# A change to a kernel

A Trainium2 kernel in Tile for eight cores. Each change is traced through the code before it is run; then its result is given, and at the end why.

## The inputs

From the reference program:

~~~python
kernel_name = 'mk_adaln_d1_jaxref_r4_281666'
~~~

The reference program's inputs, by name, type and shape, before any split over the cores:

~~~text
L0_attn_x: bfloat16 [1, 4096, 256]
L0_attn_Wq: bfloat16 [256, 256]
L0_attn_bq: bfloat16 [256]
L0_attn_Wk: bfloat16 [2, 256, 256]
L0_attn_bk: bfloat16 [2, 256]
L0_attn_Wv: bfloat16 [2, 256, 256]
L0_attn_bv: bfloat16 [2, 256]
L0_attn_Wo: bfloat16 [256, 256]
L0_attn_bo: bfloat16 [256]
L0_attn_ln_g: bfloat16 [256]
L0_attn_ln_b: bfloat16 [256]
L0_ffn_gate_w: bfloat16 [256, 8]
L0_ffn_bias: bfloat16 [8]
L0_ffn_up_w: bfloat16 [8, 256, 1024]
L0_ffn_up_b: bfloat16 [8, 1024]
L0_ffn_down_w: bfloat16 [8, 1024, 256]
L0_ffn_down_b: bfloat16 [8, 256]
L0_ffn_sw_up: bfloat16 [256, 1024]
L0_ffn_sb_up: bfloat16 [1024]
L0_ffn_sw_down: bfloat16 [1024, 256]
L0_ffn_sb_down: bfloat16 [256]
L0_c: bfloat16 [1, 256]
L0_wmod: bfloat16 [256, 1536]
~~~

## The kernel

This version passes the check below.

~~~python
import concourse.bass as bass
from concourse import mybir
from concourse.libnrt import PhysicalAddress, get_dma_mask_from_physical, logical_to_physical_core_id
F32 = mybir.dt.float32
BF = mybir.dt.bfloat16
I32 = mybir.dt.int32
U32 = mybir.dt.uint32
ACT = mybir.ActivationFunctionType
ALU = mybir.AluOpType
AX = mybir.AxisListType
ET = mybir.EngineType
GROUPS = [list(range(8))]
def input_shard_spec():
    return {"L0_attn_x": (None, ("core_a", "core_b", "hbm"), None)}
def kernel(tc, ins, outs):
    nc = tc.nc
    with (
        tc.sbuf_pool(name="sb", bufs=1) as sb,
        tc.sbuf_pool(name="wk", bufs=2) as wk,
        tc.psum_pool(name="ps", bufs=2) as ps,
        tc.manual_schedule(engines={ET.PE, ET.Activation, ET.DVE, ET.Pool}),
    ):
        _body(tc, nc, ins, outs[0], sb, wk, ps)
def _body(tc, nc, I, out, sb, wk, ps):
    V, S, G, P = nc.vector, nc.scalar, nc.gpsimd, nc.tensor
    def T(shape, dt, name):
        return sb.tile(shape, dt, name=name)
    def PS(tag, name, dt=F32):
        return ps.tile([128, 512 if dt == F32 else 1024], dt, name=name, tag=tag, bufs=4 if tag == "v" else 2)
    def MM(o, l, r, start=True, stop=True, **k):
        return P.matmul(o, lhsT=l, rhs=r, start=start, stop=stop, **k)
    cc_ = T([128, 2], BF, "ccol")
    nc.scalar.dma_start(out=cc_[:], in_=I["L0_c"].rearrange("o (k p) -> p (o k)", p=128), allow_slow_non_contiguous=True)
    x = T([128, 4, 256], BF, "x")
    nc.sync.dma_start(out=x[:], in_=I["L0_attn_x"][0].rearrange("(p t) c -> p t c", t=4))
    W = T([128, 6, 2, 256], BF, "W")
    nc.sync.dma_start(out=W[:, 0:2], in_=I["L0_attn_Wk"].rearrange("j (k p) c -> p j k c", p=128))
    wmod = T([128, 2, 1536], BF, "wmod")
    wmv = I["L0_wmod"].rearrange("(k p) n -> p k n", p=128)
    nc.sync.dma_start(out=wmod[:, :, 0:768], in_=wmv[:, :, 0:768])
    nc.sync.dma_start(out=W[:, 2:4], in_=I["L0_attn_Wv"].rearrange("j (k p) c -> p j k c", p=128))
    nc.sync.dma_start(out=W[:, 5], in_=I["L0_attn_Wo"].rearrange("(k p) c -> p k c", p=128))
    nc.sync.dma_start(out=W[:, 4], in_=I["L0_attn_Wq"].rearrange("(k p) c -> p k c", p=128))
    nc.sync.dma_start(out=wmod[:, :, 768:1536], in_=wmv[:, :, 768:1536])
    swu = T([128, 2, 1024], BF, "swu")
    nc.sync.dma_start(out=swu[:], in_=I["L0_ffn_sw_up"].rearrange("(k p) n -> p k n", p=128))
    swd = T([128, 8, 256], BF, "swd")
    nc.sync.dma_start(out=swd[:], in_=I["L0_ffn_sw_down"].rearrange("(k p) n -> p k n", p=128))
    gw = T([128, 2, 8], BF, "gw")
    nc.sync.dma_start(out=gw[:], in_=I["L0_ffn_gate_w"].rearrange("(k p) e -> p k e", p=128))
    gbr = T([128, 8], BF, "gbr")
    nc.sync.dma_start(out=gbr[:], in_=I["L0_ffn_bias"].rearrange("(o c) -> o c", o=1).to_broadcast([128, 8]))
    rows = T([72, 128], BF, "rows")
    nc.sync.dma_start(out=rows[0:64, :], in_=I["L0_ffn_up_b"].rearrange("e (a b) -> (e a) b", b=128))
    nc.sync.dma_start(out=rows[64:72, :], in_=I["L0_ffn_sb_up"].rearrange("(a b) -> a b", b=128))
    db = T([9, 256], BF, "db")
    nc.sync.dma_start(out=db[0:8, :], in_=I["L0_ffn_down_b"][:, :])
    nc.sync.dma_start(out=db[8:9, :], in_=I["L0_ffn_sb_down"].rearrange("(o c) -> o c", o=1))
    wuA = T([128, 8, 2, 1024], BF, "wuA")
    wdA = T([128, 8, 8, 256], BF, "wdA")
    E1 = 4
    def load_up(e):
        nc.sync.dma_start(out=wuA[:, e], in_=I["L0_ffn_up_w"][e].rearrange("(k p) n -> p k n", p=128))
    def load_down(e):
        nc.sync.dma_start(out=wdA[:, e], in_=I["L0_ffn_down_w"][e].rearrange("(k p) n -> p k n", p=128))
    vecs = T([128, 6], BF, "vecs")
    nc.sync.dma_start(out=vecs[:, 2:4], in_=I["L0_attn_ln_b"].rearrange("(k p) -> p k", p=128), allow_slow_non_contiguous=True)
    nc.sync.dma_start(out=vecs[:, 4:6], in_=I["L0_attn_bo"].rearrange("(k p) -> p k", p=128), allow_slow_non_contiguous=True)
    for e in range(E1):
        load_up(e)
    ones = T([128, 128], BF, "ones")
    G.memset(ones[:], 1.0)
    bq5 = T([128, 1280], BF, "bq5")
    V.memset(bq5[:, 0:512], 0.0)
    V.memset(bq5[:, 512:1280], 0.0)
    e0 = T([128, 128], BF, "e0")
    G.memset(e0[:], 0.0)
    G.memset(e0[0:1, :], 1.0)
    G.dma_start(out=bq5[0:1, 0:512], in_=I["L0_attn_bk"].rearrange("(o j) c -> o (j c)", o=1))
    id16 = T([128, 128], BF, "id16")
    G.affine_select(out=id16[:], in_=ones[:], pattern=[[-1, 128]], compare_op=ALU.is_equal, fill=0.0, base=0, channel_multiplier=1)
    epsc = T([128, 1], F32, "epsc")
    G.memset(epsc[:], 1e-5)
    half = T([128, 1], F32, "half")
    G.memset(half[:], 0.5)
    mhalf = T([128, 2], F32, "mhalf")
    G.memset(mhalf[:], -0.5)
    G.dma_start(out=bq5[0:1, 512:1024], in_=I["L0_attn_bv"].rearrange("(o j) c -> o (j c)", o=1))
    G.dma_start(out=vecs[:, 0:2], in_=I["L0_attn_ln_g"].rearrange("(k p) -> p k", p=128), allow_slow_non_contiguous=True)
    def warm(n, tag="s"):
        pwarm = PS(tag, "pwarm")
        for _ in range(n):
            MM(pwarm[:].rearrange("p (a b) -> p a b", b=128), ones[:], ones[:].unsqueeze(1).to_broadcast([128, 4, 128]))
    warm(7)
    sc = T([128, 2], BF, "sc")
    S.activation(sc[:], cc_[:], ACT.Silu)
    scf = T([128, 2], F32, "scf")
    st1 = T([128, 4, 6], F32, "st1")
    ag1 = T([128, 4, 2], F32, "ag1")
    ve1 = T([128, 4], F32, "ve1")
    rs1 = T([128, 4], F32, "rs1")
    xn = T([128, 4, 256], BF, "xn")
    for h in (0, 2):
        for t in (h, h + 1):
            V.bn_stats(st1[:, t], x[:, t])
        for t in (h, h + 1):
            V.bn_aggr(ag1[:, t], st1[:, t])
        V.tensor_scalar(ve1[:, h:h + 2], ag1[:, h:h + 2, 1], 1e-5, None, ALU.add)
        G.tensor_tensor(rs1[:, h:h + 2], ve1[:, h:h + 2], mhalf[:], ALU.pow)
    WT = T([128, 2, 4, 256], BF, "WT")
    WqT = T([128, 2, 256], BF, "WqT")
    WoT = T([128, 2, 256], BF, "WoT")
    def wprep(j, src, tag="v"):
        pw = PS(tag, "pw")
        pw3 = pw[:].rearrange("p (a b) -> p a b", b=256)
        for ch in range(2):
            for dh in range(2):
                o = pw3[:, ch, dh * 128:(dh + 1) * 128]
                dg = (ch == dh) and j < 5
                MM(o, src[:, dh, ch * 128:(ch + 1) * 128], id16[:], start=True, stop=not dg)
                if dg:
                    MM(o, id16[:], id16[:], start=False, stop=True)
        return pw3
    pks = [PS("v", "pk") for _ in range(2)]
    for t in range(2):
        MM(pks[t][:], e0[:], bq5[:, 0:512], start=True, stop=False)
    for j in range(2):
        S.copy(WT[:, :, j], wprep(j, W[:, j]))
    mod = T([128, 12], F32, "mod")
    pm = PS("k", "pm")
    def modcols(lo, hi):
        for i in range(lo, hi):
            for k in range(2):
                MM(pm[:, i:i + 1], wmod[:, k, i * 128:(i + 1) * 128], sc[:, k:k + 1], start=(k == 0), stop=(k == 1))
    modcols(0, 6)
    S.copy(mod[:, 0:2], pm[:, 0:2])
    S.activation(mod[:, 2:4], pm[:, 2:4], ACT.Identity, bias=1.0)
    S.copy(mod[:, 4:6], pm[:, 4:6])
    gg = T([128, 2], F32, "gg")
    gsg = T([128, 2], F32, "gsg")
    gmg = T([128, 2], F32, "gmg")
    G.tensor_scalar(gsg[:], mod[:, 4:6], 0.0, 2.0, ALU.is_ge, ALU.mult)
    G.tensor_scalar(gsg[:], gsg[:], 1.0, None, ALU.subtract)
    G.tensor_tensor(gmg[:], mod[:, 4:6], gsg[:], ALU.mult)
    G.tensor_scalar(gmg[:], gmg[:], 0.25, None, ALU.max)
    G.tensor_tensor(gg[:], gmg[:], gsg[:], ALU.mult)
    G.dma_start(out=bq5[0:1, 1024:1280], in_=I["L0_attn_bq"].rearrange("(o c) -> o c", o=1))
    for t in range(4):
        V.tensor_scalar(xn[:, t], x[:, t], ag1[:, t, 0:1], rs1[:, t:t + 1], ALU.subtract, ALU.mult)
    hT = T([128, 2, 512], BF, "hT")
    phs = [PS("s", "ph", BF) for _ in range(2)]
    for h in range(2):
        for k in range(2):
            for t in (2 * h, 2 * h + 1):
                P.transpose(phs[k][:, t * 128:(t + 1) * 128], xn[:, t, k * 128:(k + 1) * 128], id16[:])
        if h == 0:
            for t in (2, 3):
                pk = PS("v", "pk")
                pks.append(pk)
                MM(pk[:], e0[:], bq5[:, 0:512], start=True, stop=False)
        cs = slice(h * 256, (h + 1) * 256)
        S.activation(hT[:, 0, cs], phs[0][:, cs], ACT.Identity, bias=mod[:, 0:1], scale=mod[:, 2:3])
        V.tensor_scalar(hT[:, 1, cs], phs[1][:, cs], mod[:, 3:4], mod[:, 1:2], ALU.mult, ALU.add)
    kk = T([128, 4, 512], BF, "kk")
    vv = T([128, 4, 512], BF, "vv")
    ss = T([128, 4, 32], F32, "ss")
    rss = T([128, 4, 32], F32, "rss")
    nk = T([128, 4, 32], F32, "nk")
    rk = T([128, 4, 32], F32, "rk")
    qr = T([128, 4, 256], BF, "qr")
    q5 = T([128, 4, 256], BF, "q5")
    qs = T([128, 4, 256], BF, "qs")
    qh = T([128, 4, 256], BF, "qh")
    kr = [wk.tile([128, 512], BF, name="kr", tag="kr", bufs=4) for _ in range(4)]
    sq = [wk.tile([128, 512], BF, name="sq", tag="sq", bufs=4) for _ in range(4)]
    def h16(ap):
        return ap.rearrange("p (a b) -> p a b", b=16)
    def qf(tl, h):
        return tl[:, 2 * h:2 * h + 2].rearrange("p a b -> p (a b)")
    def projx(pp, t, rhs, last=True):
        for k in range(2):
            MM(pp, hT[:, k, t * 128:(t + 1) * 128], rhs[k], start=False, stop=(last and k == 1))
    krhs = [WT[:, k, 0:2].rearrange("p a b -> p (a b)") for k in range(2)]
    vrhs = [WT[:, k, 2:4].rearrange("p a b -> p (a b)") for k in range(2)]
    ws5 = T([128, 2, 256], BF, "ws5")
    for t in range(4):
        projx(pks[t][:], t, krhs)
        S.activation(kr[t][:], pks[t][:], ACT.Silu)
    for k in range(2):
        V.tensor_scalar(ws5[:, k], W[:, 5, k], gg[:, k:k + 1], None, ALU.mult)
    lnf = T([128, 2], F32, "lnf")
    V.tensor_copy(lnf[:], vecs[:, 0:2])
    pw3q = wprep(4, W[:, 4], "s")
    S.copy(WqT[:], pw3q)
    pw3v = [wprep(2, W[:, 2], "k"), wprep(3, W[:, 3], "k")]
    S.copy(WT[:, :, 2], pw3v[0])
    S.copy(WT[:, :, 3], pw3v[1])
    pw3o = wprep(5, ws5, "s")
    def kadd(t):
        V.tensor_scalar(kk[:, t], kr[t][:], 0.5, None, ALU.add)
    def ksq(t, e):
        e.tensor_tensor(sq[t][:], kk[:, t], kk[:, t], ALU.mult)
    def kred(t):
        V.tensor_reduce(ss[:, t], h16(sq[t][:]), AX.X, ALU.add)
    kadd(0)
    ksq(0, G)
    kadd(1)
    ksq(1, V)
    kred(1)
    kadd(2)
    mask = T([128, 8, 16], BF, "mask")
    mtmp = T([128, 8, 16], BF, "mtmp")
    G.affine_select(out=mtmp[:], in_=ones[:].rearrange("p (a b) -> p a b", b=16), pattern=[[-16, 8], [0, 16]], compare_op=ALU.is_ge, fill=0.0, base=0, channel_multiplier=1)
    ksq(2, G)
    kadd(3)
    ksq(3, V)
    kred(0)
    kred(3)
    kred(2)
    V.reciprocal(rss[:], ss[:])
    G.affine_select(out=mask[:], in_=mtmp[:], pattern=[[16, 8], [0, 16]], compare_op=ALU.is_ge, fill=0.0, base=15, channel_multiplier=-1)
    pqs = []
    for h in range(2):
        pq = PS("k", "pq") if h == 0 else PS("s", "pq")
        pqs.append(pq)
        for t in range(2):
            o = pq[:, t * 256:(t + 1) * 256]
            for k in range(2):
                MM(o, hT[:, k, (2 * h + t) * 128:(2 * h + t + 1) * 128], WqT[:, k], start=(k == 0), stop=False)
            MM(o, e0[:], bq5[:, 1024:1280], start=False, stop=True)
        S.activation(qf(qr, h), pq[:], ACT.Silu)
    dmy = T([128, 1], F32, "dmy")
    S.activation(dmy[:], epsc[:], ACT.Sqrt)
    S.activation(nk[:], ss[:], ACT.Sqrt)
    pvs = []
    for t in (3, 0, 1, 2):
        pv = PS("v", "pv")
        MM(pv[:], e0[:], bq5[:, 512:1024], start=True, stop=False)
        projx(pv[:], t, vrhs)
        pvs.append(pv)
    pvs = pvs[1:] + pvs[:1]
    pm2 = PS("k", "pm2")
    for i in range(6, 10):
        for k in range(2):
            MM(pm2[:, i:i + 1], wmod[:, k, i * 128:(i + 1) * 128], sc[:, k:k + 1], start=(k == 0), stop=(k == 1))
    pub = PS("k", "pub", BF)
    P.transpose(pub[:, 0:72], rows[:], id16[0:72, 0:72])
    ub = T([128, 72], F32, "ub")
    for h in range(2):
        V.tensor_scalar(qf(q5, h), qf(qr, h), 0.5, None, ALU.add)
    m01 = T([128, 2], F32, "m01")
    V.tensor_reduce(m01[:, 0:1], mask[:, 0:8:2, 0], AX.X, ALU.add)
    V.tensor_reduce(m01[:, 1:2], mask[:, 1:8:2, 0], AX.X, ALU.add)
    V.scalar_tensor_tensor(rk[:], nk[:], 1e-6, rss[:], ALU.subtract, ALU.mult)
    S.copy(vv[:, 3], pvs[3][:])
    S.copy(mod[:, 6:8], pm2[:, 6:8])
    S.activation(mod[:, 8:10], pm2[:, 8:10], ACT.Identity, bias=1.0)
    S.copy(ub[:], pub[:, 0:72])
    kh3 = T([128, 512], BF, "kh3")
    cent = T([128, 2, 256], BF, "cent")
    cbase = T([128, 256], BF, "cbase")
    G.memset(cbase[:], -1.0 / 256.0)
    for k in range(2):
        G.affine_select(out=cent[:, k], in_=cbase[:], pattern=[[-1, 256]], compare_op=ALU.not_equal, fill=255.0 / 256.0, base=128 * k, channel_multiplier=1)
    lnb = T([128, 2, 128], BF, "lnb")
    bog = T([128, 2], F32, "bog")
    dgb = T([128, 2, 128], BF, "dgb")
    G.tensor_tensor(bog[:], vecs[:, 4:6], gg[:], ALU.mult)
    for k in range(2):
        G.tensor_copy(lnb[:, k], vecs[:, 2 + k:3 + k].to_broadcast([128, 128]))
    G.tensor_tensor(h16(kh3[:]), h16(kk[:, 3]), rk[:, 3].unsqueeze(2).to_broadcast([128, 32, 16]), ALU.mult)
    S.copy(WoT[:], pw3o)
    Wg = T([128, 2, 256], BF, "Wg")
    for k in range(2):
        S.mul(Wg[:, k], pw3o[:, k], lnf[:, k:k + 1])
    pst = PS("s", "pst")
    pst3 = pst[:, 0:128].rearrange("p (g d) -> p g d", d=32)
    def vsc(t):
        V.tensor_tensor(h16(vv[:, t]), h16(pvs[t][:]), rk[:, t].unsqueeze(2).to_broadcast([128, 32, 16]), ALU.mult)
    def states(t):
        for g in range(4):
            for q in range(4):
                c = g * 128 + q * 32
                kt = kh3[:, c:c + 32] if t == 3 else kk[:, t, c:c + 32]
                MM(pst3[32 * q:32 * q + 32, g], vv[:, t, c:c + 32], kt, start=(t == 0 and g == 0), stop=(t == 2), skip_group_check=True)
    for t in range(3):
        vsc(t)
    for t in (0, 1, 3, 2):
        states(t)
    S.activation(qf(qs, 0), qf(q5, 0), ACT.Square)
    S.activation(qf(qs, 1), qf(q5, 1), ACT.Square)
    mskd = T([128, 4, 16], F32, "mskd")
    mine = T([128, 4, 16], BF, "mine")
    V.tensor_scalar(mskd[:], pst3[:, :, 0:16], m01[:, 0:1], None, ALU.mult)
    V.scalar_tensor_tensor(mine[:], pst3[:, :, 16:32], m01[:, 1:2], mskd[:], ALU.mult, ALU.add)
    every = T([128, 8, 64], BF, "every")
    full = T([128, 8, 4, 256], BF, "full")
    with tc.collective(replica_groups=GROUPS, shared_outs=[every[:]], sems=1) as cc:
        (recv,) = cc.sems
        cc.remote_dma_broadcast_einops(every[:], mine[:].rearrange("p g d -> p (g d)"), remote_sem=recv, repeat="R p f -> S p R f")
        cc.wait_inc(recv, 16, acquire=[every[:]])
    V.tensor_copy(wuA[0:1, E1:8, 0, 0], mine[0:1, 0, 0:8 - E1])
    V.tensor_copy(wdA[0:1, :, 0, 0], mine[0:1, 0, 0:8])
    for e in range(E1, 8):
        load_up(e)
    for e in range(8):
        load_down(e)
    ssq = T([128, 4, 16], F32, "ssq")
    rsq = T([128, 4, 16], F32, "rsq")
    nq = T([128, 4, 16], F32, "nq")
    rq = T([128, 4, 16], F32, "rq")
    def q16(tl, h):
        return tl[:, 2 * h:2 * h + 2].rearrange("p t (a b) -> p t a b", b=16)
    for h in range(2):
        V.tensor_reduce(ssq[:, 2 * h:2 * h + 2], q16(qs, h), AX.X, ALU.add)
    V.reciprocal(rsq[:], ssq[:])
    WX = T([128, 2, 512], BF, "WX")
    pc = PS("k", "pc")
    pc3 = pc[:].rearrange("p (a b) -> p a b", b=256)
    for m in range(2):
        for k in range(2):
            MM(pc3[:, m], cent[:, k, m * 128:(m + 1) * 128], Wg[:, k], start=(k == 0), stop=(k == 1))
    S.copy(WX[:, :, 0:256], pc3)
    pcg = PS("k", "pcg")
    for k in range(2):
        G.tensor_scalar(dgb[:, k], id16[:], bog[:, k:k + 1], None, ALU.mult)
    for o in range(2):
        for k in range(2):
            MM(pcg[:, o * 128:(o + 1) * 128], lnb[:, k], WoT[:, k, o * 128:(o + 1) * 128], start=(k == 0), stop=False)
        MM(pcg[:, o * 128:(o + 1) * 128], ones[:], dgb[:, o], start=False, stop=True)
    warm(4, "k")
    cga = T([128, 256], F32, "cga")
    S.copy(cga[:], pcg[:, 0:256])
    S.activation(nq[:], ssq[:], ACT.Sqrt)
    V.scalar_tensor_tensor(rq[:], nq[:], 1e-6, rsq[:], ALU.subtract, ALU.mult)
    def qhat(h, e):
        e.tensor_tensor(q16(qh, h), q16(q5, h), rq[:, 2 * h:2 * h + 2].unsqueeze(3).to_broadcast([128, 2, 16, 16]), ALU.mult)
    for k in range(2):
        G.tensor_copy(WX[:, k, 256:512], cent[:, k])
    qhat(0, V)
    qhat(1, G)
    xc = T([128, 4, 256], F32, "xc")
    for t in range(4):
        G.tensor_tensor(xc[:, t], x[:, t], cga[:], ALU.add)
    scb = T([128, 2, 128], BF, "scb")
    iota8 = T([128, 8], F32, "iota8")
    kc = T([128, 9], F32, "kc")
    w9b = T([128, 4, 9], BF, "w9b")
    on8 = T([128, 8], F32, "on8")
    G.iota(iota8[:], pattern=[[1, 8]], base=0, channel_multiplier=0, allow_small_or_imprecise_dtypes=True)
    G.iota(kc[:], pattern=[[1, 9]], base=1, channel_multiplier=0, allow_small_or_imprecise_dtypes=True)
    G.memset(w9b[:], 1.0)
    G.memset(on8[:], 1.0)
    for k in range(2):
        G.tensor_copy(scb[:, k], sc[:, k:k + 1].to_broadcast([128, 128]))
    pss = PS("s", "pss")
    for r in range(8):
        MM(pss[:, 0:64], id16[:], every[:, r], start=(r == 0), stop=(r == 7))
    s0 = T([128, 32], F32, "s0")
    sp = T([128, 2, 16], F32, "sp")
    V.tensor_scalar(s0[:], pss[:, 0:32], 1.0 / (4096.0 * 4096.0), None, ALU.mult)
    V.tensor_tensor(sp[:].rearrange("p a b -> p (a b)"), s0[:], pss[:, 32:64], ALU.mult)
    ST = T([128, 2, 8, 16], BF, "ST")
    for a in range(2):
        V.tensor_tensor(ST[:, a], mask[:], sp[:, a].unsqueeze(1).to_broadcast([128, 8, 16]), ALU.mult)
    qT = T([128, 4, 2, 128], BF, "qT")
    for h in range(2):
        pqt = PS("k", "pqt", BF)
        for t in range(2):
            for a in range(2):
                P.transpose(pqt[:, (2 * t + a) * 128:(2 * t + a + 1) * 128], qh[:, 2 * h + t, a * 128:(a + 1) * 128], id16[:])
        (S.copy if h == 0 else V.tensor_copy)(qT[:, 2 * h:2 * h + 2].rearrange("p t a b -> p (t a b)"), pqt[:, 0:512])
    MS = T([128, 2, 512], BF, "MS")
    for a in range(2):
        pms = PS("s", "pms")
        MM(pms[:], ST[:, a].rearrange("p a b -> p (a b)"), WX[:, a])
        for lo in (256, 0):
            (S.copy if a == 0 else V.tensor_copy)(MS[:, a, lo:lo + 256], pms[:, lo:lo + 256])
    x1 = T([128, 4, 256], F32, "x1")
    va = T([128, 4, 2], F32, "va")
    stv = T([128, 6], F32, "stv")
    sdA = T([128, 4], F32, "sdA")
    rsA = T([128, 4], F32, "rsA")
    st2 = T([128, 4, 6], F32, "st2")
    ag2 = T([128, 4, 2], F32, "ag2")
    sdB = T([128, 4], F32, "sdB")
    rsB = T([128, 4], F32, "rsB")
    nbB = T([128, 4], F32, "nbB")
    xn2 = T([128, 4, 256], BF, "xn2")
    h2T = T([128, 2, 512], BF, "h2T")
    junk = T([128, 256], BF, "junk")
    pys = []
    for t in range(4):
        py = PS("v", "py")
        for lo in (256, 0):
            for a in range(2):
                MM(py[:, lo:lo + 256], qT[:, t, a], MS[:, a, lo:lo + 256], start=(a == 0), stop=(a == 1))
        pys.append(py)
        if t == 1:
            V.bn_stats(stv[:], py[:, 256:512])
            V.bn_aggr(va[:, t], stv[:])
        else:
            S.activation(junk[:], py[:, 256:512], ACT.Square, scale=0.0625, accum_out=va[:, t, 1:2])
        if t % 2 == 1:
            S.activation(sdA[:, t - 1:t + 1], va[:, t - 1:t + 1, 1], ACT.Sqrt, bias=epsc[:])
    def x1stat(t):
        V.scalar_tensor_tensor(x1[:, t], pys[t][:, 0:256], rsA[:, t:t + 1], xc[:, t], ALU.mult, ALU.add)
    def h2tr(h, ph):
        for k in range(2):
            for t in range(2):
                P.transpose(ph[k][:, t * 128:(t + 1) * 128], xn2[:, 2 * h + t, k * 128:(k + 1) * 128], id16[:])
    def h2ev(h, k, ph, e):
        o, i = h2T[:, k, h * 256:(h + 1) * 256], ph[k][:, 0:256]
        if e is S:
            S.activation(o, i, ACT.Identity, bias=mod[:, 6 + k:7 + k], scale=mod[:, 8 + k:9 + k])
        else:
            V.tensor_scalar(o, i, mod[:, 8 + k:9 + k], mod[:, 6 + k:7 + k], ALU.mult, ALU.add)
    warm(6, "s")
    V.reciprocal(rsA[:, 0:2], sdA[:, 0:2])
    x1stat(0)
    x1stat(1)
    V.bn_stats(st2[:, 0], x1[:, 0])
    V.bn_stats(st2[:, 1], x1[:, 1])
    V.bn_aggr(ag2[:, 0], st2[:, 0])
    V.reciprocal(rsA[:, 2:4], sdA[:, 2:4])
    V.bn_aggr(ag2[:, 1], st2[:, 1])
    x1stat(2)
    S.activation(sdB[:, 0:2], ag2[:, 0:2, 1], ACT.Sqrt, bias=epsc[:])
    V.reciprocal(rsB[:, 0:2], sdB[:, 0:2])
    x1stat(3)
    V.scalar_tensor_tensor(nbB[:, 0:2], ag2[:, 0:2, 0], -1.0, rsB[:, 0:2], ALU.mult, ALU.mult)
    V.bn_stats(st2[:, 2], x1[:, 2])
    for t in range(2):
        S.activation(xn2[:, t], x1[:, t], ACT.Identity, bias=nbB[:, t:t + 1], scale=rsB[:, t:t + 1])
    V.bn_stats(st2[:, 3], x1[:, 3])
    for t in (2, 3):
        V.bn_aggr(ag2[:, t], st2[:, t])
    S.activation(sdB[:, 2:4], ag2[:, 2:4, 1], ACT.Sqrt, bias=epsc[:])
    pwx = PS("k", "pwx")
    for t in range(2):
        for _ in range(2):
            MM(pwx[:].rearrange("p (a b) -> p a b", b=256), ones[:], xn2[:, t].unsqueeze(1).to_broadcast([128, 2, 256]))
    ph0 = [PS("s", "ph2", BF), PS("s", "ph2", BF)]
    h2tr(0, ph0)
    h2ev(0, 0, ph0, S)
    V.reciprocal(rsB[:, 2:4], sdB[:, 2:4])
    for t in (2, 3):
        V.tensor_scalar(xn2[:, t], x1[:, t], ag2[:, t, 0:1], rsB[:, t:t + 1], ALU.subtract, ALU.mult)
    h2ev(0, 1, ph0, V)
    ph1 = [PS("k", "ph2", BF), PS("k", "ph2", BF)]
    h2tr(1, ph1)
    h2ev(1, 0, ph1, S)
    S.activation(dmy[:], epsc[:], ACT.Gelu)
    h2ev(1, 1, ph1, V)
    pz = PS("s", "pz")
    for t in range(4):
        for k in range(2):
            MM(pz[:, t * 8:t * 8 + 8], h2T[:, k, t * 128:(t + 1) * 128], gw[:, k], start=(k == 0), stop=(k == 1))
    zz = T([128, 4, 8], F32, "zz")
    V.tensor_tensor(zz[:], pz[:, 0:32].rearrange("p (a b) -> p a b", b=8), gbr[:].unsqueeze(1).to_broadcast([128, 4, 8]), ALU.add)
    th = T([128, 4, 8], F32, "th")
    S.activation(th[:], zz[:], ACT.Tanh, scale=0.5)
    sg = T([128, 4, 8], F32, "sg")
    V.tensor_scalar(sg[:], th[:], 0.5, 0.5, ALU.mult, ALU.add)
    m8 = T([128, 4, 8], F32, "m8")
    i8 = T([128, 4, 8], U32, "i8")
    for t in range(4):
        V.max(m8[:, t], sg[:, t])
    for t in range(4):
        V.max_index(i8[:, t], m8[:, t], sg[:, t])
    fi = T([128, 4, 2], F32, "fi")
    V.tensor_copy(fi[:], i8[:, :, 0:2])
    oh = T([128, 2, 4, 8], F32, "oh")
    for s in range(2):
        V.tensor_tensor(oh[:, s], iota8[:].unsqueeze(1).to_broadcast([128, 4, 8]), fi[:, :, s:s + 1].to_broadcast([128, 4, 8]), ALU.is_equal)
    msk = T([128, 4, 8], BF, "msk")
    V.tensor_tensor(msk[:], oh[:, 0], oh[:, 1], ALU.add)
    pcnt = PS("s", "pcnt")
    pgb = PS("k", "pgb")
    ha = T([128, 8, 512], BF, "ha")
    def up(w, m, bias):
        pu = PS("v", "pu")
        for k in range(2):
            MM(pu[:], w(k, m), h2T[:, k], start=(k == 0), stop=(k == 1))
        S.activation(ha[:, m], pu[:], ACT.Gelu, bias=bias[:, m:m + 1])
    def swup(k, m):
        return swu[:, k, m * 128:(m + 1) * 128]
    def swdn(m):
        return swd[:, m]
    def down(D, w, m, last=True):
        for t in range(4):
            MM(D[t // 2][:, (t % 2) * 256:(t % 2) * 256 + 256], ha[:, m, t * 128:(t + 1) * 128], w(m), start=(m == 0 and t % 2 == 0), stop=(m == 7 and last), skip_group_check=True)
    for m in range(6):
        up(swup, m, ub[:, 64:72])
    for k in range(2):
        MM(pgb[:, 0:256], scb[:, k], wmod[:, k, 1280:1536], start=(k == 0), stop=(k == 1))
    for t in range(4):
        MM(pcnt[:, 0:8], ones[:], msk[:, t], start=(t == 0), stop=(t == 3))
    av = T([128, 8], F32, "av")
    V.tensor_scalar(av[:], pcnt[:, 0:8], 0.0, None, ALU.is_gt)
    cum = T([128, 8], F32, "cum")
    V.tensor_tensor_scan(cum[:], on8[:], av[:], 0.0, ALU.mult, ALU.add)
    tv = T([128, 8], F32, "tv")
    V.tensor_tensor(tv[:], av[:], cum[:], ALU.mult)
    V.tensor_copy(kc[:, 8:9], cum[:, 7:8])
    eq = T([128, 9, 8], F32, "eq")
    V.tensor_tensor(eq[:], tv[:].unsqueeze(1).to_broadcast([128, 9, 8]), kc[:].unsqueeze(2).to_broadcast([128, 9, 8]), ALU.is_equal)
    li = T([128, 9, 8], F32, "li")
    V.tensor_tensor(li[:], eq[:], iota8[:].unsqueeze(1).to_broadcast([128, 9, 8]), ALU.mult)
    meta = T([128, 10], I32, "meta")
    lf = T([128, 9], F32, "lf")
    V.tensor_reduce(lf[:], li[:], AX.X, ALU.add)
    V.tensor_copy(meta[:, 0:9], lf[:])
    V.tensor_copy(meta[:, 9:10], cum[:, 7:8])
    den = T([128, 4, 1], F32, "den")
    V.tensor_tensor(den[:], m8[:, :, 0:1], m8[:, :, 1:2], ALU.add)
    V.tensor_scalar(den[:], den[:], 1e-6, None, ALU.add)
    V.reciprocal(den[:], den[:])
    ws = T([128, 4, 8], F32, "ws")
    V.tensor_tensor(ws[:], sg[:], den[:].to_broadcast([128, 4, 8]), ALU.mult)
    w8 = T([128, 4, 8], F32, "w8")
    V.tensor_tensor(w8[:], ws[:], msk[:], ALU.mult)
    V.tensor_copy(w9b[:, :, 0:8], w8[:])
    ubt = T([128, 8, 8, 8], F32, "ubt")
    V.tensor_tensor(ubt[:], eq[:, 0:8].unsqueeze(2).to_broadcast([128, 8, 8, 8]), ub[:, 0:64].rearrange("p (e m) -> p m e", m=8).unsqueeze(1).to_broadcast([128, 8, 8, 8]), ALU.mult)
    ubs = T([128, 8, 8], F32, "ubs")
    V.tensor_reduce(ubs[:], ubt[:], AX.X, ALU.add)
    wst = T([128, 4, 9, 8], F32, "wst")
    V.tensor_tensor(wst[:], eq[:].unsqueeze(1).to_broadcast([128, 4, 9, 8]), w8[:].unsqueeze(2).to_broadcast([128, 4, 9, 8]), ALU.mult)
    wsel = T([128, 4, 9], F32, "wsel")
    V.tensor_reduce(wsel[:], wst[:], AX.X, ALU.add)
    why = "the list holds expert indices 0..7"
    def pick(k):
        r = nc.values_load(meta[0:1, k:k + 1], engines=[ET.PE], min_val=0, max_val=7, skip_runtime_bounds_check_because=why)
        def u(kk_, m):
            return wuA[:, bass.ds(r, 1), kk_, m * 128:(m + 1) * 128].rearrange("p o c -> p (o c)")
        def d(m):
            return wdA[:, bass.ds(r, 1), m].rearrange("p o c -> p (o c)")
        return u, d
    DS = [PS("k", "DS0"), PS("s", "DS1")]
    for m in range(4):
        down(DS, swdn, m, last=False)
    for m in range(6, 8):
        up(swup, m, ub[:, 64:72])
        down(DS, swdn, m - 2, last=False)
    down(DS, swdn, 6, last=False)
    pw9 = PS("s", "pw9", BF)
    for t in range(4):
        P.transpose(pw9[0:9, t * 128:(t + 1) * 128], w9b[:, t], id16[:])
    w9T = T([9, 512], BF, "w9T")
    V.tensor_copy(w9T[:], pw9[0:9, 0:512])
    down(DS, swdn, 7, last=False)
    for t in range(4):
        MM(DS[t // 2][:, (t % 2) * 256:(t % 2) * 256 + 256], w9T[:, t * 128:(t + 1) * 128], db[:], start=False, stop=True, skip_group_check=True)
    acc = T([128, 4, 256], F32, "acc")
    for h in range(2):
        V.tensor_copy(acc[:, 2 * h:2 * h + 2].rearrange("p a b -> p (a b)"), DS[h][:])
    gb = T([128, 256], F32, "gb")
    gsgn = T([128, 256], F32, "gsgn")
    gmag = T([128, 256], F32, "gmag")
    V.tensor_scalar(gsgn[:], pgb[:, 0:256], 0.0, 2.0, ALU.is_ge, ALU.mult)
    V.tensor_scalar(gsgn[:], gsgn[:], 1.0, None, ALU.subtract)
    V.tensor_tensor(gmag[:], pgb[:, 0:256], gsgn[:], ALU.mult)
    V.scalar_tensor_tensor(gb[:], gmag[:], 0.25, gsgn[:], ALU.max, ALU.mult)
    nact = nc.values_load(meta[0:1, 9:10], min_val=2, max_val=8, skip_runtime_bounds_check_because="two to eight experts are in use")
    u0, d0 = pick(0)
    for m in range(8):
        up(u0, m, ubs[:, 0])
    def step(k, dprev):
        u, d = pick(k)
        D = [PS("k", "D0"), PS("s", "D1")]
        for m in range(8):
            down(D, dprev, m)
            up(u, m, ubs[:, k])
        for t in range(4):
            V.scalar_tensor_tensor(acc[:, t], D[t // 2][:, (t % 2) * 256:(t % 2) * 256 + 256], wsel[:, t, k - 1:k], acc[:, t], ALU.mult, ALU.add)
        return d
    def nest(k, dprev):
        with tc.If(nact > k):
            d = step(k, dprev)
            if k < 7:
                nest(k + 1, d)
    _, dlast = pick(8)
    nest(2, step(1, d0))
    res = full[:, 0]
    ov = out[0].rearrange("(r p t) c -> p r t c", r=8, t=4)
    pds = [None] * 4
    mx = T([128, 4], F32, "mx")
    ag = T([128, 4, 256], F32, "ag")
    def fin_acc(t):
        pd = PS("v", "pd")
        for m in range(8):
            MM(pd[:, 0:256], ha[:, m, t * 128:(t + 1) * 128], dlast(m), start=(m == 0), stop=(m == 7))
        V.scalar_tensor_tensor(acc[:, t], pd[:, 0:256], wsel[:, t, 8:9], acc[:, t], ALU.mult, ALU.add)
        G.tensor_tensor(ag[:, t], acc[:, t], gb[:], ALU.mult)
    def fin_max(t):
        V.tensor_reduce(mx[:, t:t + 1], acc[:, t], AX.X, ALU.max, apply_absolute_value=True)
    def fin_eps(t):
        V.tensor_scalar(mx[:, t:t + 1], mx[:, t:t + 1], 1e-5, None, ALU.add)
    def route(arm):
        rank = arm.logical % 8
        dst = logical_to_physical_core_id(arm.logical - rank, arm.node_id_4)
        return rank, PhysicalAddress.from_phys(dst, node_id=arm.node_id_4), get_dma_mask_from_physical(arm.pa.phys, dst)
    def arrivals(arm):
        me, n = arm.pa.phys, 0
        for r in range(1, 8):
            src = logical_to_physical_core_id(arm.logical + r, arm.node_id_4)
            n += bin(get_dma_mask_from_physical(src, me)).count("1")
        return n
    with tc.collective(replica_groups=GROUPS, shared_outs=[full[:]], sems=8) as cc:
        def send(t):
            for arm in tc.SwitchCoreId([ET.Pool, ET.SP], n=256):
                if arm.logical % 8 == 0:
                    if t == 0:
                        cc.wait_entry_barrier(synchronizes=[full[:]])
                    nc.sync.dma_start(out=ov[:, 0:1, t], in_=full[:, 0:1, t])
                    cc.wait_inc(cc.sems[t], arrivals(arm), acquire=[full[:, 1:8, t]])
                    if t > 0:
                        nc.sync.dma_start(out=ov[:, 1:8, t - 1], in_=full[:, 1:8, t - 1])
                    if t == 3:
                        nc.sync.dma_start(out=ov[:, 1:8, t], in_=full[:, 1:8, t])
                else:
                    rank, pa, mask = route(arm)
                    cc.remote_dma(full[:, rank, t], res[:, t], remote_sem=cc.sems[t], local_sem=cc.sems[4 + t], pid=pa.pnc, routing_id=pa.rid, dma_engine_mask=mask)
                    if t == 3:
                        for u in range(4):
                            cc.wait_inc(cc.sems[4 + u], bin(mask).count("1"), acquire_for_writing=[res[:, u]], block_collective=True)
        def fin_res(t):
            V.reciprocal(mx[:, t:t + 1], mx[:, t:t + 1])
            V.scalar_tensor_tensor(res[:, t], ag[:, t], mx[:, t:t + 1], x1[:, t], ALU.mult, ALU.add)
            send(t)
        fin_acc(0)
        fin_max(0)
        for t in range(1, 4):
            fin_acc(t)
            fin_eps(t - 1)
            fin_max(t)
            fin_res(t - 1)
        fin_eps(3)
        fin_res(3)
~~~

## The check

Each version is built for the chip and then run in the instruction-level simulator with its race detector on. The run must end, and the outputs must be finite and agree with the reference within bounds. A version can fail by a data race, a semaphore race, a deadlock, NaN or inf, wrong values, a read of memory that it has not written, or a refusal by the build. The simulator fills memory that was never written with NaN and refuses most reads of bytes that still belong to an earlier tile. Tile gives a tile its slot at its first write; tiles of one tag take their slots in the order in which the code first writes them, while other ready work may be reordered; a deadlock over slots is found when the kernel is built.

## Change 1, to the kernel above

~~~diff
--- before.py
+++ after.py
@@ -42,6 +42,9 @@
     nc.sync.dma_start(out=W[:, 5], in_=I["L0_attn_Wo"].rearrange("(k p) c -> p k c", p=128))
     nc.sync.dma_start(out=W[:, 4], in_=I["L0_attn_Wq"].rearrange("(k p) c -> p k c", p=128))
     nc.sync.dma_start(out=wmod[:, :, 768:1536], in_=wmv[:, :, 768:1536])
+    vecs = T([128, 6], BF, "vecs")
+    nc.sync.dma_start(out=vecs[:, 2:4], in_=I["L0_attn_ln_b"].rearrange("(k p) -> p k", p=128), allow_slow_non_contiguous=True)
+    nc.sync.dma_start(out=vecs[:, 4:6], in_=I["L0_attn_bo"].rearrange("(k p) -> p k", p=128), allow_slow_non_contiguous=True)
     swu = T([128, 2, 1024], BF, "swu")
     nc.sync.dma_start(out=swu[:], in_=I["L0_ffn_sw_up"].rearrange("(k p) n -> p k n", p=128))
     swd = T([128, 8, 256], BF, "swd")
@@ -58,14 +61,11 @@
     nc.sync.dma_start(out=db[8:9, :], in_=I["L0_ffn_sb_down"].rearrange("(o c) -> o c", o=1))
     wuA = T([128, 8, 2, 1024], BF, "wuA")
     wdA = T([128, 8, 8, 256], BF, "wdA")
-    E1 = 4
+    E1 = 3
     def load_up(e):
         nc.sync.dma_start(out=wuA[:, e], in_=I["L0_ffn_up_w"][e].rearrange("(k p) n -> p k n", p=128))
     def load_down(e):
         nc.sync.dma_start(out=wdA[:, e], in_=I["L0_ffn_down_w"][e].rearrange("(k p) n -> p k n", p=128))
-    vecs = T([128, 6], BF, "vecs")
-    nc.sync.dma_start(out=vecs[:, 2:4], in_=I["L0_attn_ln_b"].rearrange("(k p) -> p k", p=128), allow_slow_non_contiguous=True)
-    nc.sync.dma_start(out=vecs[:, 4:6], in_=I["L0_attn_bo"].rearrange("(k p) -> p k", p=128), allow_slow_non_contiguous=True)
     for e in range(E1):
         load_up(e)
     ones = T([128, 128], BF, "ones")
@@ -478,20 +478,25 @@
     pcnt = PS("s", "pcnt")
     pgb = PS("k", "pgb")
     ha = T([128, 8, 512], BF, "ha")
-    def up(w, m, bias):
+    hs_ = [kk[:, m] for m in range(4)] + [vv[:, m] for m in range(4)]
+    ha_ = [ha[:, m] for m in range(8)]
+    ND = 3
+    def up(w, m, bias, dst=None):
         pu = PS("v", "pu")
         for k in range(2):
             MM(pu[:], w(k, m), h2T[:, k], start=(k == 0), stop=(k == 1))
-        S.activation(ha[:, m], pu[:], ACT.Gelu, bias=bias[:, m:m + 1])
+        S.activation((dst or ha_)[m], pu[:], ACT.Gelu, bias=bias[:, m:m + 1])
     def swup(k, m):
         return swu[:, k, m * 128:(m + 1) * 128]
     def swdn(m):
         return swd[:, m]
-    def down(D, w, m, last=True):
+    def down1(D, w, m, t, src=None, stop=False):
+        MM(D[t // 2][:, (t % 2) * 256:(t % 2) * 256 + 256], (src or ha_)[m][:, t * 128:(t + 1) * 128], w(m), start=(m == 0 and t % 2 == 0), stop=stop, skip_group_check=True)
+    def down(D, w, m, src=None, last=True):
         for t in range(4):
-            MM(D[t // 2][:, (t % 2) * 256:(t % 2) * 256 + 256], ha[:, m, t * 128:(t + 1) * 128], w(m), start=(m == 0 and t % 2 == 0), stop=(m == 7 and last), skip_group_check=True)
+            down1(D, w, m, t, src, stop=(m == 7 and last))
     for m in range(6):
-        up(swup, m, ub[:, 64:72])
+        up(swup, m, ub[:, 64:72], hs_)
     for k in range(2):
         MM(pgb[:, 0:256], scb[:, k], wmod[:, k, 1280:1536], start=(k == 0), stop=(k == 1))
     for t in range(4):
@@ -538,23 +543,18 @@
             return wdA[:, bass.ds(r, 1), m].rearrange("p o c -> p (o c)")
         return u, d
     DS = [PS("k", "DS0"), PS("s", "DS1")]
-    for m in range(4):
-        down(DS, swdn, m, last=False)
-    for m in range(6, 8):
-        up(swup, m, ub[:, 64:72])
-        down(DS, swdn, m - 2, last=False)
-    down(DS, swdn, 6, last=False)
+    up(swup, 6, ub[:, 64:72], hs_)
+    down(DS, swdn, 0, hs_, last=False)
+    up(swup, 7, ub[:, 64:72], hs_)
+    for m in range(1, ND):
+        down(DS, swdn, m, hs_, last=False)
     pw9 = PS("s", "pw9", BF)
     for t in range(4):
         P.transpose(pw9[0:9, t * 128:(t + 1) * 128], w9b[:, t], id16[:])
     w9T = T([9, 512], BF, "w9T")
     V.tensor_copy(w9T[:], pw9[0:9, 0:512])
-    down(DS, swdn, 7, last=False)
-    for t in range(4):
-        MM(DS[t // 2][:, (t % 2) * 256:(t % 2) * 256 + 256], w9T[:, t * 128:(t + 1) * 128], db[:], start=False, stop=True, skip_group_check=True)
     acc = T([128, 4, 256], F32, "acc")
-    for h in range(2):
-        V.tensor_copy(acc[:, 2 * h:2 * h + 2].rearrange("p a b -> p (a b)"), DS[h][:])
+    accb = qs
     gb = T([128, 256], F32, "gb")
     gsgn = T([128, 256], F32, "gsgn")
     gmag = T([128, 256], F32, "gmag")
@@ -566,14 +566,22 @@
     u0, d0 = pick(0)
     for m in range(8):
         up(u0, m, ubs[:, 0])
+        if m == 3:
+            for t in range(4):
+                MM(DS[t // 2][:, (t % 2) * 256:(t % 2) * 256 + 256], w9T[:, t * 128:(t + 1) * 128], db[:], start=False, stop=False, skip_group_check=True)
+    DD = [[PS('v', 'D0'), PS('v', 'D1')], [PS('k', 'D2'), PS('s', 'D3')]]
     def step(k, dprev):
         u, d = pick(k)
-        D = [PS("k", "D0"), PS("s", "D1")]
+        D = DD[k % 2]
         for m in range(8):
             down(D, dprev, m)
             up(u, m, ubs[:, k])
         for t in range(4):
-            V.scalar_tensor_tensor(acc[:, t], D[t // 2][:, (t % 2) * 256:(t % 2) * 256 + 256], wsel[:, t, k - 1:k], acc[:, t], ALU.mult, ALU.add)
+            pd = D[t // 2][:, (t % 2) * 256:(t % 2) * 256 + 256]
+            if k == 1:
+                V.tensor_scalar(acc[:, t], pd, wsel[:, t, 0:1], None, ALU.mult)
+            else:
+                V.scalar_tensor_tensor(acc[:, t], pd, wsel[:, t, k - 1:k], acc[:, t], ALU.mult, ALU.add)
         return d
     def nest(k, dprev):
         with tc.If(nact > k):
@@ -587,14 +595,29 @@
     pds = [None] * 4
     mx = T([128, 4], F32, "mx")
     ag = T([128, 4, 256], F32, "ag")
-    def fin_acc(t):
+    af = acc
+    ORDER = (0, 2, 1, 3)
+    shc = xc
+    for t in ORDER[0:2]:
+        S.copy(accb[:, t], acc[:, t])
+    def fin_shared(t):
+        for m in range(ND, 8):
+            down1(DS, swdn, m, t, hs_)
+    def fin_acc(i):
+        t = ORDER[i]
         pd = PS("v", "pd")
+        sh = DS[t // 2][:, (t % 2) * 256:(t % 2) * 256 + 256]
         for m in range(8):
             MM(pd[:, 0:256], ha[:, m, t * 128:(t + 1) * 128], dlast(m), start=(m == 0), stop=(m == 7))
-        V.scalar_tensor_tensor(acc[:, t], pd[:, 0:256], wsel[:, t, 8:9], acc[:, t], ALU.mult, ALU.add)
-        G.tensor_tensor(ag[:, t], acc[:, t], gb[:], ALU.mult)
+            if m == 3:
+                MM(sh, id16[:], accb[:, t], start=False, stop=True, skip_group_check=True)
+                S.copy(shc[:, t], sh)
+                if i < 2:
+                    S.copy(accb[:, ORDER[i + 2]], acc[:, ORDER[i + 2]])
+        V.scalar_tensor_tensor(af[:, t], pd[:, 0:256], wsel[:, t, 8:9], shc[:, t], ALU.mult, ALU.add)
+        G.tensor_tensor(ag[:, t], af[:, t], gb[:], ALU.mult)
     def fin_max(t):
-        V.tensor_reduce(mx[:, t:t + 1], acc[:, t], AX.X, ALU.max, apply_absolute_value=True)
+        V.tensor_reduce(mx[:, t:t + 1], af[:, t], AX.X, ALU.max, apply_absolute_value=True)
     def fin_eps(t):
         V.tensor_scalar(mx[:, t:t + 1], mx[:, t:t + 1], 1e-5, None, ALU.add)
     def route(arm):
@@ -608,33 +631,37 @@
             n += bin(get_dma_mask_from_physical(src, me)).count("1")
         return n
     with tc.collective(replica_groups=GROUPS, shared_outs=[full[:]], sems=8) as cc:
-        def send(t):
+        def send(i):
+            t = ORDER[i]
             for arm in tc.SwitchCoreId([ET.Pool, ET.SP], n=256):
                 if arm.logical % 8 == 0:
-                    if t == 0:
+                    if i == 0:
                         cc.wait_entry_barrier(synchronizes=[full[:]])
                     nc.sync.dma_start(out=ov[:, 0:1, t], in_=full[:, 0:1, t])
                     cc.wait_inc(cc.sems[t], arrivals(arm), acquire=[full[:, 1:8, t]])
-                    if t > 0:
-                        nc.sync.dma_start(out=ov[:, 1:8, t - 1], in_=full[:, 1:8, t - 1])
-                    if t == 3:
-                        nc.sync.dma_start(out=ov[:, 1:8, t], in_=full[:, 1:8, t])
+                    for u in ([ORDER[i - 1]] if i else []) + ([t] if i == 3 else []):
+                        nc.sync.dma_start(out=ov[:, 1:8, u], in_=full[:, 1:8, u])
                 else:
                     rank, pa, mask = route(arm)
                     cc.remote_dma(full[:, rank, t], res[:, t], remote_sem=cc.sems[t], local_sem=cc.sems[4 + t], pid=pa.pnc, routing_id=pa.rid, dma_engine_mask=mask)
-                    if t == 3:
+                    if i == 3:
                         for u in range(4):
                             cc.wait_inc(cc.sems[4 + u], bin(mask).count("1"), acquire_for_writing=[res[:, u]], block_collective=True)
-        def fin_res(t):
+        def fin_res(i):
+            t = ORDER[i]
             V.reciprocal(mx[:, t:t + 1], mx[:, t:t + 1])
             V.scalar_tensor_tensor(res[:, t], ag[:, t], mx[:, t:t + 1], x1[:, t], ALU.mult, ALU.add)
-            send(t)
+            send(i)
+        fin_shared(ORDER[0])
+        fin_shared(ORDER[1])
         fin_acc(0)
-        fin_max(0)
-        for t in range(1, 4):
-            fin_acc(t)
-            fin_eps(t - 1)
-            fin_max(t)
-            fin_res(t - 1)
-        fin_eps(3)
+        fin_max(ORDER[0])
+        for i in range(1, 4):
+            if i > 1:
+                fin_shared(ORDER[i])
+            fin_acc(i)
+            fin_eps(ORDER[i - 1])
+            fin_max(ORDER[i])
+            fin_res(i - 1)
+        fin_eps(ORDER[3])
         fin_res(3)
~~~

### Trace

1. Hunks in order.
 - `vecs` and two of its loads move earlier on the sync queue; shape is unchanged.
 - `E1` goes 4 to 3, so load ranges and the dummy `wuA` write shift.
 - `up` gains `dst`, `down` splits into `down1`. `hs_` is four slices of `kk` and four of `vv`, taking the shared expert's hidden values. `ND = 3`.
 - Shared downs run for m 0..2 only; the copy of `DS` to `acc` goes; `accb = qs`.
 - Bias matmuls into `DS` move to m == 3 of expert 0.
 - `DD` holds four PSUM tiles (two "v", one "k", one "s"), reused by step parity. Step 1 initialises `acc`.
 - The tail adds `fin_shared`, an identity matmul of `accb` into `DS`, and a copy to `shc = xc`.
 - Token order becomes (0, 2, 1, 3) in compute and sends.

2. `vecs`: do any readers precede a writer? Columns 2:6 are written by sync loads, 0:2 by `G.dma_start(out=vecs[:, 0:2]`. The readers (`lnf`, `bog`, `lnb`) all come later in the code, and the tile is created before all three loads. Nothing changes but time.

3. `E1 = 3`: the early loop loads experts 0, 1, 2. The dummy write is `wuA[0:1, 3:8, 0, 0]` from `mine[0:1, 0, 0:5]`: five elements on each side, and `mine` has 16 there. Then `range(3, 8)` loads the rest. All eight experts are loaded.

4. `hs_`: is `kk` or `vv` still needed when Gelu overwrites it? `kk` is last read by `kh3` and `states`; `vv` by `states`. Those instructions precede the recurrence output `mine`, hence the whole attention output. The slices belong to the same sb tiles, so Tile sees the write after read. Shape `kk[:, m]` is [128, 512] BF, equal to `ha[:, m]`. Ups m 0..5 write `hs_` 0..5, then 6 and 7 before the routed ups. `ha` is first written by `up(u0, m, ...)` for all eight m before step 1 reads it.

5. `DS` sums. `start` is true for m == 0 and even t: t=0 clears `DS[0]`'s bank and t=2 clears `DS[1]`'s. The t=1 and t=3 matmuls find clear bits and overwrite their own columns. By the Trainium skill's PSUM page, that is the allowed form for groups in disjoint columns. m = 1, 2 add. At expert 0's m == 3, `w9T` times `db` adds with `start=False`. `fin_shared(t)` adds m 3..7, so m 0..7 occur once each per t. The identity matmul adds `accb[:, t]`. Does `stop=True` for t=0 harm t=1 in the same bank? The same page gives `last_mm` no observable effect, and `skip_group_check=True` is set on it and on later matmuls.

6. Bank conflict: `S.copy(shc[:, 0], sh)` reads `DS[0]`, and `fin_shared(1)` later writes that bank from the PE. Both are accesses to one tile, and Tile serialises two engines on one bank of a tensor. In between, the PE writes the "v" tile and `DS[1]`. No unordered pair appears.

7. Slots of "k" and "s". On "k" the first writes run `ph2`, `ph2`, `pgb`, `DS0`, `D2`. `pgb` and `DS0` take the two released `ph2` slots, and `D2` waits for `pgb`, whose last reader is `V.tensor_tensor(gmag[:], pgb...)`, ahead of step 1 on DVE. On "s": `pz`, `pcnt`, `DS1`, `pw9`, `D3`. `DS1` takes `pz`'s slot, `pw9` that of `pcnt` (read by `av`), and `D3` that of `pw9`, read by the `w9T` copy. None of these readers depends on a later PE instruction. `DS` stays to the end, and no later tile asks for "k" or "s".

8. Slots of "v", four of them. k=1 uses `DD[1]`, which is "k"/"s". k=2 uses `DD[0]`: `D0` and `D1` are first written there, taking two slots from Gelu'd `pu` tiles and leaving two for `pu`. Each `pu` needs only one Gelu to free it, so two slots progress. k=3 reuses `D2`/`D3`: `start` on m == 0 clears each bank, after DVE's read of step 1, an ordering visible on the same tile. k=4 and 6 reuse `D0`/`D1`, k=5 and 7 `D2`/`D3`. After the nest `pd` needs "v" slots; all `D0`/`D1` accessors are earlier in program order. How a slot first taken in an outer `tc.If` and last read in an inner one is released is not in the printed lines; the skill does not say, so it remains a residual uncertainty.

9. `acc`: step 1 runs unconditionally and writes all four t through `tensor_scalar` with `wsel[:, t, 0:1]`, a [128, 1] F32 pointer. PSUM to SBUF on VectorE is legal. Later steps add. For nact = 2, `acc` holds expert 0 and the tail adds the last expert through `dlast` and `wsel` column 8. For nact = 8, steps 1..7 cover experts 0..6. No expert is missed or doubled.

10. `accb = qs`: last old reader is the `ssq` reduction; [128, 4, 256] BF fits. Copies: t=0 and t=2 before the tail, t=1 inside `fin_acc(0)`, t=3 inside `fin_acc(1)`. Matmul reads: 0, 2, 1, 3, each after its copy. Each `acc[:, t]` is overwritten through `af` only in its own `fin_acc`, after its copy to `accb`. Rounding to BF costs at most about 2^-8 of the partial sum, comparable to the BF hidden values and weights.

11. `shc = xc`: old readers are the `x1stat` calls, long before. `S.copy(shc[:, t], sh)` writes F32 ahead of the DVE read. That DVE instruction has one PSUM tensor (`pd`) and one SBUF tensor, within the one-PSUM-input rule.

12. Is there a cycle in the tail? ACT order: `accb` 0, `accb` 2, `shc` 0, `accb` 1, `shc` 2, `accb` 3, `shc` 1, `shc` 3. PE: shared 0, shared 2, then `fin_acc(0)` to m=3, `sh`, m=4..7. `shc` 0 waits on PE `sh`, which waits only on `accb` 0. `accb` 1 needs `acc[:, 1]` from the steps. Shared 1 waits for `shc` 0's read. Every wait points backwards.

13. Sends. i=0, t=0: entry barrier, own row out, wait `sems[0]`. i=1, t=2: wait `sems[2]`, then rows of 0 go out. i=2, t=1: rows of 2. i=3, t=3: rows of 1 and 3. Each was acquired beforehand. Senders use `sems[t]` and `sems[4 + t]` with t once each, and at i == 3 all four local semaphores are waited for. `fin_eps(ORDER[i - 1])`, then `fin_res(i - 1)`, keeps `mx` columns matched. `res[:, t]` is written before its send.

14. Weighing: no fault was followed to a failure. The riskiest new access is the set of `DS` accumulators held open to the tail beside reused `DD` tiles; `start=(m == 0 and t % 2 == 0)` together with separate slots closes it. What remains is slot handling of `D0`/`D1` across nested `If` blocks and the BF rounding of `acc`. The forecast is a pass.

Verdict before the run: it passes the check (chance of passing: 80 in 100).

### Result

The version deadlocked.

~~~text
concourse.bass_interp.DeadlockException: Deadlock detected!
Tile pu_1322 (needed by I-1314, BassTileConditionalBlock from kernel.py::587) is waiting for a slot of tag 'v' of pool 'ps' (bufs=4); only 2 of that tag's slots are held (by D0_876, D1_877), but this control-flow block can't start until as many are free as its body uses.
If the tiles on a line above must be live at the same time, raise bufs= for their tag or give some of them another tag.
Core 0 deadlocked waiting for tile slot pu_1322 (space=PSUM, bytes=262144, tag=Some("v_ps_101")) in instruction I-1314
~~~

## Trying a fix

The message says that a conditional block, I-1314, cannot start: of tag "v" (bufs=4) `D0_876` and `D1_877` hold two slots, and its body needs more than the remaining two, with `pu_1322` waiting. `tc.If(nact > k)` is the only conditional that calls `step`. Each step makes eight `pu` tiles, which likely lets the body claim all four slots. The line `DD = [[PS('v', 'D0'), ...` set this off: it makes one `D0` and `D1` that the even steps k = 2, 4 and 6 share. Step 8 counted `pu` reuse by single Gelus, which does not answer the block's demand at its start. A repair must leave no long-lived "v" tile at a block's start. `DS` occupies one slot each of "k" and "s", so each `step` can make its own pair on "v", released with that step.

~~~diff
--- before.py
+++ after.py
@@ -570,8 +570,7 @@
             for t in range(4):
                 MM(DS[t // 2][:, (t % 2) * 256:(t % 2) * 256 + 256], w9T[:, t * 128:(t + 1) * 128], db[:], start=False, stop=False, skip_group_check=True)
-    DD = [[PS('v', 'D0'), PS('v', 'D1')], [PS('k', 'D2'), PS('s', 'D3')]]
     def step(k, dprev):
         u, d = pick(k)
-        D = DD[k % 2]
+        D = [PS("v", "D0"), PS("v", "D1")]
         for m in range(8):
             down(D, dprev, m)
~~~

Each pair is made, accumulated and read within one step, so all four "v" slots can come free before a nested block or the tail. Within a step the pair holds two slots and the `pu` tiles alternate over two, each freed by its Gelu. `DS` keeps its slots and blocks ask for no "k" or "s" slot. The risk is a block that counts six tiles instead of four slots, or a hidden fault in the new tail. Chance of passing: 80 in 100.

The patched version passed the check.

The pass confirms that four "v" slots suffice once each step makes its pair; the body's demand stays an inference, and nothing ran on a chip. It cures the fault, giving up the fixed pairs that alternate by parity and the "k" and "s" accumulators. "No long-lived "v" tile" is too strict: a body that asks for no more than is left would do. For "six tiles", a step makes ten: two `D` and eight `pu`.

## Why change 1 failed

The deciding rule comes from the message: this control-flow block can't start until as many slots of the tag are free as its body uses, so slots that the body's own Gelus would free later do not help it to start. A pair shared by k = 2, 4 and 6 stays live across the inner blocks and cannot be handed back before them. In the passing kernel `step` made its `D` tiles per call under "k" and "s", so only `pu` tiles used "v" there.

On a chip. The build stops while the instructions are being ordered, so no program exists and nothing reaches a chip.

The trace in hindsight. Step 8 went wrong. It wrote "leaving two for `pu`. Each `pu` needs only one Gelu to free it, so two slots progress", which assumes that a `tc.If` can start with two free slots and recycle them, as straight code could. It also left open how slots are released across nested blocks, and step 14 carried that into the forecast as a small remainder.

The printed lines showed the pressure: `bufs=4` for "v", `DD` built outside `step`, `DD[k % 2]` taken again at k = 4 and 6, and `nest(k + 1, d)` called inside `with tc.If(nact > k)`. Before the change a body made the same eight `pu` tiles with no `D` tile on "v". The patched version puts a pair there too and passes, so the tag was not the fault in itself; the pair's life across blocks was.

Step 12 looked for a cycle in the tail alone, so it could not meet this one. The tag orders of step 7, the expert count of step 9 and the send order of step 13 hold.

To carry over. When tiles that the body does not use stay live across the start of a `tc.If` block, subtract their slots from the tag's `bufs` and compare the rest with the slots that the whole body uses of that tag, not with what one instruction needs at a time. Do not count above the tag's `bufs`: the patched body makes ten "v" tiles and passes with four slots.
